# A change to a kernel

A Trainium2 kernel in raw Bass. Each change is traced through the code before it is run; then its result is given, and at the end why.

## The inputs

The reference program's inputs, by name, type and shape:

~~~text
x: float32 [1, 256, 512]
ctx_1024: float32 [1, 25088, 512]
L0_xattn_Wq_c: float32 [512, 512]
L0_xattn_bq_c: float32 [512]
L0_xattn_Wk_s: float32 [512, 512]
L0_xattn_bk_s: float32 [512]
L0_xattn_Wv_s: float32 [512, 512]
L0_xattn_bv_s: float32 [512]
L0_xattn_Wq_s: float32 [512, 512]
L0_xattn_bq_s: float32 [512]
L0_xattn_Wk_c: float32 [512, 512]
L0_xattn_bk_c: float32 [512]
L0_xattn_Wv_c: float32 [512, 512]
L0_xattn_bv_c: float32 [512]
L0_xattn_Wg: float32 [512, 1024]
L0_xattn_bg: float32 [512]
L0_attn_Wq: float32 [512, 1024]
L0_attn_bq: float32 [1024]
L0_attn_Wk: float32 [512, 1024]
L0_attn_bk: float32 [1024]
L0_attn_Wv: float32 [512, 1024]
L0_attn_bv: float32 [1024]
L0_attn_Wo: float32 [1024, 512]
L0_ffn_gate_w: float32 [512, 32]
L0_ffn_shared_gate_w: float32 [512, 1024]
L0_ffn_shared_up_w: float32 [512, 1024]
L0_ffn_shared_down_w: float32 [1024, 512]
L0_ffn_routed_gate_w: float32 [32, 512, 1024]
L0_ffn_routed_up_w: float32 [32, 512, 1024]
L0_ffn_routed_down_w: float32 [32, 1024, 512]
~~~

## The kernel

This version passes the check below. Parts that the changes do not touch are left out, as marked.

~~~python
import concourse.bass as bass
from concourse import mybir
from contextlib import ExitStack
F32 = mybir.dt.float32
F32R = mybir.dt.float32r
BF16 = mybir.dt.bfloat16
I32 = mybir.dt.int32
ACT = mybir.ActivationFunctionType
ALU = mybir.AluOpType
AX_X = mybir.AxisListType.X
P = 128
D = 512
NQ = 256
NK = 25088
HC = D // P
QT = NQ // P
BLK = 512
NB = NK // BLK
# ... lines 19 to 22 left out
DA = NH * DK
# ... lines 24 to 33 left out
XSCALE = float(D) ** -0.5
# ... lines 35 to 38 left out
assert NB * BLK == NK and NB % 2 == 1 and (E + 1) % RING == 0 and NSEL == HC * P
class Chain:
    def __init__(self, eng, sem):
        self.eng, self.sem, self.n, self.i, self.per = eng, sem, 0, None, 0
    def __call__(self, ins):
        self.n += 1
        ins.then_inc(self.sem, 1)
        self.eng.wait_ge(self.sem, self.n if self.i is None else self.i * self.per + self.n)
# ... lines 47 to 51 left out
def perceiver_layer(nc, a):
    with ExitStack() as ctx:
        LOW = 16512
        RINGB = 81888
        WB = D * FI * 4 // P
        def at(name, shape, dt, offset):
            return nc.alloc_sbuf_tensor_at(name, shape, dt, offset=offset)
        cursor = [LOW]
        def place(name, shape, dt=F32):
# ... lines 61 to 63 left out
            t = at(name, shape, dt, cursor[0])
            cursor[0] += (size + 31) // 32 * 32
            assert cursor[0] <= RINGB, (name, cursor[0])
            return t
        ident = place("ident", [P, P])
# ... lines 69 to 76 left out
        x = place("x", [P, QT, D])
# ... lines 78 to 81 left out
        rows = place("rows", [P, 5 * D])
        shared_low = cursor[0]
        acc = place("acc", [P, QT, D])
# ... lines 85 to 87 left out
        q_hi = place("q_hi", [P, HC, NQ], F32R)
        q_lo = place("q_lo", [P, HC, NQ], F32R)
        s2c = place("s2c", [P, QT, D])
        gate2 = place("gate2", [P, QT, D])
        w_gate2 = place("w_gate2", [P, HC, D])
        w_gate1 = at("w_gate1", [P, HC, D], F32, cursor[0] - HC * D * 4)
        acc_t = at("acc_t", [P, HC, NQ], F32, shared_low + 1 * 4096)
# ... lines 95 to 101 stand in the diff
        qpad = place("qpad", [P, AC, 2, NQ])
        k_t = place("k_t", [P, AC, NQ])
        va = place("va", [P, QT, DA])
        cursor[0] = small
        y = place("y", [P, QT, D])
        y_t = place("y_t", [P, HC, NQ])
        gsel = place("gsel", [P, QT, E, SLOT])
# ... lines 109 to 116 left out
        dd = place("dd", [P, D])
        scat_at = cursor[0]
        scat = place("scat", [P, NQ])
        slot_rep = at("slot_rep", [P, QT, P], F32, scat_at)
        cmp = at("cmp", [P, E, OV], F32, small + 4096 * 2 + 8192)
# ... lines 122 to 126 left out
        counts, extra, before, upto0, upto1 = (place(n, [P, E])[:, :] for n in
                                               ("counts", "extra", "before", "upto0", "upto1"))
# ... lines 129 to 132 left out
        tok = place("tok", [P, 10 * QT])
        maxlog, tscale, eidm, rank, passes, tile_no, rem, is_more, s_first, s_more = (
            tok[:, k * QT:(k + 1) * QT] for k in range(10))
        kb = HC * BLK * 4
        nat = [at(f"nat{k}", [P, KT, D], F32, RINGB + k * kb) for k in range(2)]
        ctt = [at(f"ctt{k}", [P, HC, BLK], F32, RINGB + (2 + k) * kb) for k in range(2)]
        nat_hi = [at(f"nat_hi{k}", [P, KT, D], F32R, RINGB + (4 + k) * kb) for k in range(2)]
# ... lines 140 to 155 stand in the diff
        pavg = at("pavg", [P, QT, NQ], F32, o)
        pavg_t = at("pavg_t", [P, QT, NQ], F32, o + 2048)
        bias2 = at("bias2", [P, NQ], F32, o + 4096)
        bqs_rep = at("bqs_rep", [P, HC, P], F32, o + 5120)
        o = RINGB + 12 * kb
        w_qc, w_ks, w_kc, w_qs, w_vc, sel_t = (at(n, [P, HC, D], F32, o + k * kb) for k, n in
                                              enumerate(("w_qc", "w_ks", "w_kc", "w_qs", "w_vc", "sel_t")))
        w_vs = at("w_vs", [P, HC, D], F32, RINGB + 3 * kb)
        w_q = at("w_q", [P, HC, DA], F32, RINGB + 2 * 3 * WB)
        w_k = at("w_k", [P, HC, DA], F32, RINGB + (2 * 3 + 1) * WB)
        w_v = at("w_v", [P, HC, DA], F32, RINGB + (2 * 3 + 2) * WB)
        w_o = at("w_o", [P, AC, D], F32, RINGB + 2 * 3 * WB)
        o_t = at("o_t", [P, AC, NQ], F32, RINGB + (2 * 3 + 1) * WB)
        patt = at("patt", [P, HB, 384], F32, RINGB + (2 * 3 + 1) * WB + 8192)
        patt_t = at("patt_t", [P, 2, 384], F32, RINGB + (2 * 3 + 2) * WB)
        wg = [at(f"wg{k}", [P, HC, FI], F32, RINGB + 3 * k * WB) for k in range(RING)]
        wu = [at(f"wu{k}", [P, HC, FI], F32, RINGB + (3 * k + 1) * WB) for k in range(RING)]
        wd = [at(f"wd{k}", [P, IC, D], F32, RINGB + (3 * k + 2) * WB) for k in range(RING)]
        ps = ctx.enter_context(nc.psum_tensor("ps", [P, 8, 512], F32))
        def bank(k, n=1):
            return ps[:, k, :] if n == 1 else ps[:, k:k + n, :]
        b_qc, b_kc, b_ks, b_qs = cols[:, 0:4], cols[:, 4:8], cols[:, 8:12], cols[:, 12:16]
        b_q, b_k = cols[:, 16:24], cols[:, 24:32]
        r_vc, r_vs, r_g, r_v = rows[:, 0:D], rows[:, D:2 * D], rows[:, 2 * D:3 * D], rows[:, 3 * D:5 * D]
        names = """
        x_loaded cols_loaded rows_loaded wqc_loaded wks_loaded wkc_loaded wqs_loaded wvc_loaded sel_loaded
        wg2_loaded wg1_loaded wvs_loaded nat_loaded0 nat_loaded1 ctt_loaded0 ctt_loaded1 watt_loaded wo_loaded
        gw_loaded0 gw_loaded1 gw_loaded2 uw_loaded0 uw_loaded1 uw_loaded2 dw_loaded0 dw_loaded1 dw_loaded2
        wr_loaded out_stored
        consts_made pool_step dve_step act_step
        var_ready sd_ready
        xn_ready ct_in_psum ct_lo_ready ct_hi_ready qc_in_psum qc_ready kc_in_psum kc_ready qk_in_psum cb_in_psum
        qhi_ready qlo_ready rep_ready bias2_in_psum bias2_ready kq_in_psum kq_ready vc_in_psum vc_ready
        sc2_in_psum sc2_taken neg2_ready p2_ready pavg_ready pavgt_in_psum pavgt_ready s2ct_in_psum s2ct_ready
# ... lines 190 to 196 stand in the diff
        y_ready yt_in_psum yt_ready logits_in_psum maxlog_ready token_scale_ready onehot_ready ranks_in_psum
        sh_gate_in_psum sh_up_in_psum sh_silu_ready sh_h_ready sh_down_done
        gsel_ready gather_in_psum gather_ready slotrep_ready slotrow_in_psum slotrow_ready
        xg_ready gate_done silu_ready up_done h_ready ht_in_psum ht_ready down_done d_ready scat_ready
        scatter_done overflow_known out_ready
        """.split()
        s = {n: ctx.enter_context(nc.semaphore(n)) for n in names}
# ... lines 204 to 210 left out
        stats, mv, rstd = cell(0, 12), cell(12, 4), cell(16, 2)
        cb, mrun, nbias, dmax = cell(18, 2), [cell(20, 2), cell(22, 2)], [cell(24, 2), cell(26, 2)], cell(28, 2)
        bmax, alpha, rsum, lrun = cell(30, 2), [cell(32, 2), cell(34, 2)], [cell(36, 2), cell(38, 2)], cell(40, 2)
        lrec, max2, neg2, sum2, rec2 = cell(42, 2), cell(44, 4), cell(48, 4), cell(52, 4), cell(80, 4)
# ... lines 215 to 218 left out
        def chunks(w, n=P):
            return w.rearrange("(c p) n -> p c n", p=n)
        @block.sync
        def _(sp):
            sp.dma_start(x[:, :, :], a["x"].rearrange("a (t p) d -> p (a t) d", p=P)).then_inc(s["x_loaded"], 16)
            sp.dma_start(cols[:, :], a["bias_cols"]).then_inc(s["cols_loaded"], 16)
            sp.dma_start(w_router[:, :, :], chunks(a["w_router"])).then_inc(s["wr_loaded"], 16)
            for dst, src, sem in ((w_qc, a["w_qc_t"], s["wqc_loaded"]), (w_kc, a["w_kc_t"], s["wkc_loaded"]),
                                  (w_ks, a["w_ks"], s["wks_loaded"]), (w_qs, a["w_qs"], s["wqs_loaded"])):
                sp.dma_start(dst[:, :, :], chunks(src)).then_inc(sem, 16)
            sp.dma_start(rows[:, :], a["bias_rows"].partition_broadcast(P)).then_inc(s["rows_loaded"], 16)
            def load_block(b, par):
                first = b * BLK
                sp.dma_start(ctt[par][:, :, :], chunks(a["ctx_t"])[:, :, bass.ds(first, BLK)]).then_inc(ctt_loaded[par], 16)
                sp.dma_start(nat[par][:, :, :], a["ctx_rows"][bass.ds(first, BLK), :].rearrange("(t p) d -> p t d", p=P)
                             ).then_inc(nat_loaded[par], 16)
            sp.dma_start(w_vc[:, :, :], chunks(a["w_vc_t"])).then_inc(s["wvc_loaded"], 16)
            sp.dma_start(sel_t[:, :, :], chunks(a["sel_t"])).then_inc(s["sel_loaded"], 16)
# ... lines 237 to 254 stand in the diff
            sp.wait_ge(s["ctt_hi_ready"], NB - 1)
            sp.wait_ge(s["ctt_lo_ready"], NB - 1)
            sp.dma_start(w_vs[:, :, :], chunks(a["w_vs_t"])).then_inc(s["wvs_loaded"], 16)
            def load_expert(k, g, u, d):
                sp.dma_start(wg[k][:, :, :], g).then_inc(gw_loaded[k], 16)
                sp.dma_start(wu[k][:, :, :], u).then_inc(uw_loaded[k], 16)
                sp.dma_start(wd[k][:, :, :], d).then_inc(dw_loaded[k], 16)
            def expert_weights(e):
# ... lines 263 to 269 stand in the diff
            sp.dma_start(w_o[:, :, :], chunks(a["w_o"])).then_inc(s["wo_loaded"], 16)
            sp.wait_ge(s["ao_in_psum"], 2)
            load_expert(2, *expert_weights(1))
            def next_expert(e, k):
                g, u, d = expert_weights(e)
                sp.wait_ge(s["gate_done"], e - 2)
                sp.dma_start(wg[k][:, :, :], g).then_inc(gw_loaded[k], 16)
# ... lines 277 to 289 left out
            with sp.Fori(1, (E - 2) // RING) as g:
# ... lines 291 to 294 left out
            with sp.If(more > 0):
                with sp.Fori(0, OV) as o:
# ... lines 297 to 307 left out
        def _(pool):
            step = Chain(pool, s["pool_step"])
            step(pool.memset(ident[:, :], 0.0))
            step(pool.affine_select(out=ident[:, :], in_=ident[:, :], compare_op=ALU.not_equal, fill=1.0, base=0,
# ... lines 312 to 319 left out
            step(pool.memset(upper[:, :], 1.0))
            step(pool.affine_select(out=upper[:, :], in_=upper[:, :], compare_op=ALU.is_gt, fill=0.0, base=0,
                                    pattern=[[1, P]], channel_multiplier=-1))
            step(pool.iota(iota32i[:, :], pattern=[[1, SLOT]], base=0, channel_multiplier=0))
            step(pool.tensor_copy(iota32[:, :], iota32i[:, :]))
            for j in range(JG):
                step(pool.iota(slot_tab_i[j * SLOT:(j + 1) * SLOT, :], pattern=[[SLOT, E + OV]], base=0,
# ... lines 327 to 333 stand in the diff
            mm = pe.matmul
            def transposes(src, dst, sem, rows_n=QT, cols_n=HC):
                for t in range(rows_n):
# ... lines 337 to 342 stand in the diff
                for o in range(n_out):
                    for c in range(HC):
                        last = mm(out[:, o, :], w[:, c, o * P:(o + 1) * P], act[:, c, :], start=(c == 0), stop=(c == HC - 1))
                    if per:
                        last.then_inc(sem, 1)
                if not per:
                    last.then_inc(sem, 1)
# ... lines 350 to 360 left out
            def transpose_probs(b):
                pe.wait_ge(s["exp_ready"], b + 1)
                for q in range(QT):
                    for t in range(KT):
                        last = pe.transpose(ps[:, 4 + q, t * P:(t + 1) * P], pexp[:, q, t * P:(t + 1) * P], ident[:, :])
                last.then_inc(s["pt_in_psum"], 1)
            def products(b, par):
# ... lines 368 to 371 left out
                pe.wait_ge(s["acc_ready"], b + 1)
# ... lines 373 to 381 left out
            transposes(xn, by_chunk(0), s["ct_in_psum"])
# ... lines 383 to 385 left out
            weight_stationary(by_chunk(2), w_qc, c_t, HC, s["qc_in_psum"])
            pe.wait_ge(s["wkc_loaded"], 16)
            weight_stationary(by_chunk(4), w_kc, c_t, HC, s["kc_in_psum"])
            pe.wait_ge(s["qc_ready"], 1)
            pe.wait_ge(s["wks_loaded"], 16)
            weight_stationary(by_chunk(6), w_ks, qc_t, HC, s["qk_in_psum"])
# ... lines 392 to 399 left out
            weight_stationary(by_chunk(2), w_qs, kc_t, HC, s["kq_in_psum"])
# ... lines 401 to 413 left out
            out = by_chunk(0)
# ... lines 415 to 422 left out
            pe.wait_ge(s["pavgt_ready"], 1)
            out = by_chunk(0)
            for o in range(HC):
                for c in range(QT):
                    last = mm(out[:, o, :], vc[:, c, o * P:(o + 1) * P], pavg_t[:, c, :], start=(c == 0), stop=(c == QT - 1))
            last.then_inc(s["s2ct_in_psum"], 1)
            for t in range(QT):
# ... lines 430 to 442 stand in the diff
                for par in (1, 0):
                    b = i * 2 + (1 if par else 2)
                    scores(b, par)
# ... lines 446 to 469 stand in the diff
            k_bank = [6, 6, 7, 7, 0, 0, 1, 1]
            for o in range(AC):
                for c in range(HC):
                    last = mm(ps[:, k_bank[o], (o % 2) * NQ:(o % 2 + 1) * NQ], w_k[:, c, o * P:(o + 1) * P], a_t[:, c, :],
                              start=(c == 0), stop=(c == HC - 1))
                last.then_inc(s["ka_in_psum"], 1)
            pe.wait_ge(s["qa_evac_act"], AC)
            pe.wait_ge(s["qa_evac_dve"], AC)
            for t in range(QT):
                for n in range(2):
                    for c in range(HC):
                        last = mm(ps[:, 2 + 2 * t + n, :], a_t[:, c, t * P:(t + 1) * P], w_v[:, c, n * D:(n + 1) * D],
# ... lines 482 to 491 left out
            def head_transposes(h):
                pe.wait_ge(s["aprob_ready"], h + 1)
                for k in range(3):
                    last = pe.transpose(ps[:, h % 2, k * P:(k + 1) * P], patt[:, h % HB, k * P:(k + 1) * P], ident[:, :])
                last.then_inc(s["apt_in_psum"], 1)
# ... lines 497 to 503 left out
                mm(o[:, 0:P], va0, patt_t[:, h % 2, 0:P], start=True, stop=True)
                mm(o[:, P:NQ], va0, patt_t[:, h % 2, P:2 * P], start=True, stop=False)
                last = mm(o[:, P:NQ], va1, patt_t[:, h % 2, 2 * P:3 * P], start=False, stop=True)
                if half:
                    last.then_inc(s["aot_in_psum"], 1)
            pe.wait_ge(s["ka_ready"], AC)
            pe.wait_ge(s["va_ready"], 4)
# ... lines 511 to 519 stand in the diff
            pe.wait_ge(s["aot_ready"], AC)
            pe.wait_ge(s["wo_loaded"], 16)
            for t in range(QT):
# ... lines 523 to 530 stand in the diff
                for c in range(HC):
                    last = mm(ps[:, 6, t * E:(t + 1) * E], y_t[:, c, t * P:(t + 1) * P], w_router[:, c, :],
                              start=(c == 0), stop=(c == HC - 1))
            last.then_inc(s["logits_in_psum"], 1)
            pe.wait_ge(gw_loaded[0], 16)
            for i in range(IC):
                if i >= 4:
                    pe.wait_ge(s["sh_silu_ready"], i - 3)
                for c in range(HC):
                    last = mm(ps[:, i % 4, 0:NQ], wg[0][:, c, i * P:(i + 1) * P], y_t[:, c, :], start=(c == 0), stop=(c == HC - 1))
# ... lines 541 to 548 left out
                if i == IC - 2:
                    pe.wait_ge(s["slotrep_ready"], 1)
                    for t in range(QT):
                        last_t = pe.transpose(ps[:, 7, t * P:(t + 1) * P], slot_rep[:, t, :], ident[:, :])
                    last_t.then_inc(s["slotrow_in_psum"], 1)
            def tokens_to_slots(half):
                src_all = gsel_ov if half == 2 else gsel[:, :, half * 16:(half + 1) * 16, :]
                pe.wait_ge(s["gsel_ready"], half + 1)
                for c in range(HC):
                    for t in range(QT):
                        src = src_all[:, t, :, :].rearrange("p e s -> p (e s)")
                        last = mm(ps[:, c, 0:src.shape[1]], y[:, t, c * P:(c + 1) * P], src, start=(t == 0), stop=(t == QT - 1))
# ... lines 561 to 563 left out
            def expert(n, k, rnd, first=False):
# ... lines 565 to 578 left out
                for m in range(2):
                    last = pe.transpose(ps[:, 2, m * P:(m + 1) * P], hh[:, m * P:(m + 1) * P], ident[:, :])
# ... lines 581 to 602 left out
            for i in range(IC):
                if i >= 4:
                    pe.wait_ge(s["sh_h_ready"], i - 3)
                for c in range(HC):
                    last = mm(ps[:, i % 4, 0:NQ], wu[0][:, c, i * P:(i + 1) * P], y_t[:, c, :], start=(c == 0), stop=(c == HC - 1))
# ... lines 608 to 617 left out
            with pe.Fori(0, (E - 2) // RING) as g:
# ... lines 619 to 622 left out
            with pe.If(more > 0):
                tokens_to_slots(2)
                pe.wait_ge(s["gather_ready"], 3 * HC)
                with pe.Fori(0, OV) as o:
                    expert(o + E, 0, o * 16 + 16 * ((E - 2) // RING + 2))
        @block.scalar
        def _(act):
# ... lines 630 to 633 left out
            def columns_hi(b, par, sixteens):
                act.wait_ge(ctt_loaded[par], sixteens)
                act.activation(ctt_hi[par][:, :, :], ctt[par][:, :, :], ACT.Copy).then_inc(s["ctt_hi_ready"], 1)
            def rows_hi(b, par, sixteens):
                act.wait_ge(nat_loaded[par], sixteens)
                act.activation(nat_hi[par][:, :, :], nat[par][:, :, :], ACT.Copy).then_inc(s["nat_hi_ready"], 1)
            def probs_hi(b):
                act.wait_ge(s["pt_in_psum"], b + 1)
                act.activation(pt_hi[:, :, :, :].rearrange("p q t n -> p q (t n)"), bank(4, 2), ACT.Copy
                               ).then_inc(s["pt_hi_ready"], 1)
            def exps(b, par):
# ... lines 645 to 648 left out
                last.then_inc(s["exp_ready"], 1)
# ... lines 650 to 660 left out
            act.activation(c_t[:, 2:4, :], ps[:, 1, :].rearrange("p (c n) -> p c n", n=NQ), ACT.Copy).then_inc(s["ct_hi_ready"], 1)
# ... lines 662 to 668 left out
            act.activation(q_hi[:, :, :], bank(6, 2).rearrange("p b (h n) -> p (b h) n", n=NQ), ACT.Copy,
                           scale=XSCALE).then_inc(s["qhi_ready"], 1)
            act.wait_ge(s["kq_in_psum"], 1)
            act.activation(kq_t[:, :, :], bank(2, 2).rearrange("p b (h n) -> p (b h) n", n=NQ), ACT.Copy).then_inc(s["kq_ready"], 1)
            columns_hi(0, 0, 16)
            act.wait_ge(s["neg2_ready"], 1)
            for t in range(4):
                last = act.activation(sc2[:, t, :], sc2[:, t, :], ACT.Exp, bias=neg2[:, t:t + 1], scale=XSCALE,
                                      accum_out=sum2[:, t:t + 1])
            last.then_inc(s["p2_ready"], 1)
            act.wait_ge(s["pavgt_in_psum"], 1)
            act.activation(pavg_t[:, :, :], ps[:, 4, :].rearrange("p (c n) -> p c n", n=NQ), ACT.Copy).then_inc(s["pavgt_ready"], 1)
# ... lines 681 to 687 stand in the diff
                two_blocks(i)
            two_blocks((NB - 1) // 2 - 1, last=True)
# ... lines 690 to 702 stand in the diff
                act.activation(qpad[0:DK, o, 0, :], ps[0:DK, 2 + o // 2, (o % 2) * NQ:(o % 2 + 1) * NQ], ACT.Identity,
                               bias=b_q[0:DK, o:o + 1]).then_inc(s["qa_evac_act"], 1)
                act.activation(qpad[DK:P, o, 1, :], ps[DK:P, 2 + o // 2, (o % 2) * NQ:(o % 2 + 1) * NQ], ACT.Identity,
                               bias=b_q[DK:P, o:o + 1]).then_inc(s["qa_evac_dve"], 1)
            for h in range(NH):
                act.wait_ge(s["abias_ready"], h + 1)
                o, m = ps[:, head_bank[h % HB], :], h % HB
                act.activation(patt[:, m, 0:P], o[:, 0:P], ACT.Exp, bias=aneg[m][:, 0:1], scale=ASCALE,
                               accum_out=asum[m][:, 0:1])
                act.activation(patt[:, m, P:3 * P], o[:, P:3 * P], ACT.Exp, bias=aneg[m][:, 1:2], scale=ASCALE,
                               accum_out=asum[m][:, 1:2]).then_inc(s["aexp_ready"], 1)
                if h >= 1:
                    act.wait_ge(s["apt_in_psum"], h)
                    act.activation(patt_t[:, (h - 1) % 2, :], ps[:, (h - 1) % 2, 0:3 * P], ACT.Copy).then_inc(s["apt_ready"], 1)
            act.wait_ge(s["apt_in_psum"], NH)
# ... lines 718 to 724 stand in the diff
                act.wait_ge(s["sh_gate_in_psum"], i + 1)
                act.activation(h_t[:, i, :], ps[:, i % 4, 0:NQ], ACT.Silu).then_inc(s["sh_silu_ready"], 1)
            def slots_out(half):
                w = OV * SLOT if half == 2 else 512
                for c in range(HC):
                    act.wait_ge(s["gather_in_psum"], half * HC + c + 1)
                    act.activation(xg_all[:, c, half * 512:half * 512 + w], ps[:, c, 0:w], ACT.Copy).then_inc(s["gather_ready"], 1)
                act.wait_ge(s["gather_ready"], (half + 1) * HC)
            def gather(n):
                act.activation(xg[:, :, :], xg_all[:, :, bass.ds(n * SLOT, SLOT)], ACT.Copy).then_inc(s["xg_ready"], 1)
            def expert(n, more=True):
# ... lines 736 to 738 left out
                act.activation(hh_t[:, :, :].rearrange("p m n -> p (m n)"), ps[:, 2, 0:2 * P], ACT.Copy).then_inc(s["ht_ready"], 1)
# ... lines 740 to 746 left out
            with act.Fori(0, (E - 2) // RING - 1) as g:
# ... lines 748 to 752 left out
            more = act.value_load(eo_i[0:1, 7:8], min_val=0, max_val=OV)
            with act.If(more > 0):
                slots_out(2)
                gather(E)
                with act.Fori(0, OV - 1) as o:
                    expert(o + E)
                expert(E + OV - 1, more=False)
# ... lines 760 to 772 stand in the diff
                step(dve.tensor_tensor(newt, rstd, rstd, ALU.mult))
                step(dve.tensor_tensor(newt, newt, var, ALU.mult))
                step(dve.tensor_scalar(newt, newt, -0.5, 1.5, ALU.mult, ALU.add))
                step(dve.tensor_tensor(rstd, rstd, newt, ALU.mult))
                for t in range(QT):
                    dve.tensor_scalar(dst[:, t, :], x[:, t, :], mv[:, 2 * t:2 * t + 1], rstd[:, t:t + 1],
                                      ALU.subtract, ALU.mult).then_inc(ready, 1)
                dve.wait_ge(ready, QT)
            def columns_lo(b, par):
                dve.wait_ge(s["ctt_hi_ready"], b + 1)
                dve.tensor_tensor(ctt_lo[par][:, :, :], ctt[par][:, :, :], ctt_hi[par][:, :, :].bitcast(F32),
                                  ALU.subtract).then_inc(s["ctt_lo_ready"], 1)
            def rows_lo(b, par):
                dve.wait_ge(s["nat_hi_ready"], b + 1)
                dve.tensor_tensor(nat_lo[par][:, :, :], nat[par][:, :, :], nat_hi[par][:, :, :].bitcast(F32),
                                  ALU.subtract).then_inc(s["nat_lo_ready"], 1)
            def probs_lo(b):
                dve.wait_ge(s["pt_hi_ready"], b + 1)
                dve.tensor_tensor(pt_lo[:, :, :, :].rearrange("p q t n -> p q (t n)"), bank(4, 2),
                                  pt_hi[:, :, :, :].rearrange("p q t n -> p q (t n)").bitcast(F32),
                                  ALU.subtract).then_inc(s["pt_lo_ready"], 1)
            def block_max(b, par):
                dve.wait_ge(s["scores_ready"], b + 1)
                step(dve.reduce_max(bmax, bank(2 * (1 - par), 2), AX_X))
                step(dve.tensor_tensor(bmax, bmax, cb, ALU.add))
                step(dve.tensor_tensor(mrun[par], mrun[1 - par], bmax, ALU.max))
                dve.tensor_tensor(nbias[par], cb, mrun[par], ALU.subtract)
                dve.tensor_tensor(dmax, mrun[1 - par], mrun[par], ALU.subtract).then_inc(s["bias_ready"], 1)
            def accumulate(b, par):
                dve.wait_ge(s["pv_in_psum"], b + 1)
                dve.wait_ge(s["alpha_ready"], b + 1)
                for q in range(QT):
                    dve.scalar_tensor_tensor(acc[:, q, :], acc[:, q, :], alpha[par][:, q:q + 1], ps[:, 6 + q, :],
                                             ALU.mult, ALU.add)
                step(dve.tensor_tensor(lrun, lrun, alpha[par], ALU.mult))
# ... lines 808 to 813 stand in the diff
            dve.wait_ge(s["cols_loaded"], 16)
            dve.wait_ge(s["consts_made"], 1)
            for c in range(HC):
                last = dve.tensor_scalar(bqs_rep[:, c, :], ones[:, :], b_qs[:, c:c + 1], None, ALU.mult)
            last.then_inc(s["rep_ready"], 1)
            dve.wait_ge(s["qc_in_psum"], 1)
            for c in range(HC):
                last = dve.tensor_scalar(qc_t[:, c, :], ps[:, 2 + c // 2, (c % 2) * NQ:(c % 2 + 1) * NQ], b_qc[:, c:c + 1],
                                         None, ALU.add)
# ... lines 823 to 825 left out
            step(dve.tensor_scalar(cb, ps[:, 0, 0:2], XSCALE, None, ALU.mult))
            dve.scalar_tensor_tensor(q_lo[:, :, :].rearrange("p c n -> p (c n)"), bank(6, 2).rearrange("p b n -> p (b n)"),
                                     XSCALE, q_hi[:, :, :].bitcast(F32).rearrange("p c n -> p (c n)"),
                                     ALU.mult, ALU.subtract).then_inc(s["qlo_ready"], 1)
# ... lines 830 to 833 left out
            for t in range(QT):
                last = dve.tensor_tensor(vc[:, t, :], ps[:, 4 + t, :], r_vc, ALU.add)
            last.then_inc(s["vc_ready"], 1)
            columns_lo(0, 0)
            dve.wait_ge(s["sc2_in_psum"], 1)
            dve.wait_ge(s["bias2_ready"], 1)
            for t in range(4):
                last = dve.tensor_tensor(sc2[:, t, :], ps[:, t // 2, (t % 2) * NQ:(t % 2 + 1) * NQ], bias2[:, :], ALU.add)
# ... lines 842 to 844 left out
            dve.tensor_scalar(neg2, max2, -XSCALE, None, ALU.mult).then_inc(s["neg2_ready"], 1)
            dve.wait_ge(s["p2_ready"], 1)
            step(dve.reciprocal(rec2, sum2))
            step(dve.tensor_scalar(rec2, rec2, 0.5, None, ALU.mult))
            for t in range(QT):
                step(dve.tensor_scalar(pavg[:, t, :], sc2[:, 2 + t, :], rec2[:, 2 + t:3 + t], None, ALU.mult))
                last = dve.scalar_tensor_tensor(pavg[:, t, :], sc2[:, t, :], rec2[:, t:t + 1], pavg[:, t, :], ALU.mult, ALU.add)
            last.then_inc(s["pavg_ready"], 1)
            dve.memset(lrun, 0.0)
            step(dve.memset(mrun[1], LOWEST))
            block_max(0, 0)
            dve.wait_ge(s["s2ct_in_psum"], 1)
# ... lines 857 to 868 stand in the diff
                    probs_lo(b - 1)
                    rows_lo(b, par)
                    dve.wait_ge(s["alpha_ready"], b)
                    block_max(b, par)
                    if par or not last:
                        columns_lo(b + 1, 1 - par)
                    accumulate(b - 1, 1 - par)
            with dve.Fori(0, (NB - 1) // 2 - 1) as i:
                step.enter(i, 8)
                two_blocks(i)
            step.leave((NB - 1) // 2 - 1)
            two_blocks((NB - 1) // 2 - 1, last=True)
# ... lines 881 to 907 stand in the diff
                dve.tensor_scalar(k_t[:, o, :], ps[:, k_bank[o], (o % 2) * NQ:(o % 2 + 1) * NQ], b_k[:, o:o + 1], None,
                                  ALU.add).then_inc(s["ka_ready"], 1)
            for n in range(4):
                dve.wait_ge(s["va_in_psum"], n + 1)
                dve.tensor_tensor(va[:, n // 2, (n % 2) * D:(n % 2 + 1) * D], ps[:, 2 + n, :], r_v[:, (n % 2) * D:(n % 2 + 1) * D],
                                  ALU.add).then_inc(s["va_ready"], 1)
            def head_max(h):
# ... lines 915 to 918 left out
                dve.tensor_scalar(aneg[m], amax[m], -ASCALE, None, ALU.mult).then_inc(s["abias_ready"], 1)
            def head_norm(h):
# ... lines 921 to 923 left out
                dve.tensor_scalar(patt[:, m, 0:P], patt[:, m, 0:P], arec[m][:, 0:1], None, ALU.mult)
                dve.tensor_scalar(patt[:, m, P:3 * P], patt[:, m, P:3 * P], arec[m][:, 1:2], None, ALU.mult
# ... lines 926 to 932 left out
                if h + 2 < NH:
                    head_max(h + 2)
                head_norm(h)
                if h >= 4 and h % 2 == 0:
                    pair_out((h - 4) // 2)
            pair_out(AC - 2)
            pair_out(AC - 1)
# ... lines 940 to 948 stand in the diff
            dve.wait_ge(s["maxlog_ready"], 1)
            wide = [P, QT, E]
            step(dve.tensor_tensor(onehot[:, :, :], logits[:, :, :], maxlog.unsqueeze(2).to_broadcast(wide), ALU.is_equal))
            step(dve.tensor_scalar(iota_m[:, :], iota32[:, :], float(-E), None, ALU.add))
            step(dve.tensor_tensor(logits[:, :, :], onehot[:, :, :], iota_m[:, :].unsqueeze(1).to_broadcast(wide), ALU.mult))
            step(dve.tensor_reduce(eidm, logits[:, :, :], axis=AX_X, op=ALU.min))
            dve.tensor_tensor(onehot[:, :, :], iota_m[:, :].unsqueeze(1).to_broadcast(wide),
# ... lines 956 to 958 left out
            for t in range(QT):
                step(dve.tensor_scalar(y[:, t, :], y[:, t, :], tscale[:, t:t + 1], None, ALU.mult))
            dve.wait_ge(s["ranks_in_psum"], 1)
            step(dve.tensor_tensor(logits[:, :, :], ps[:, 6, 64:128].rearrange("p (t e) -> p t e", e=E), onehot[:, :, :], ALU.mult))
            step(dve.tensor_reduce(rank, logits[:, :, :], axis=AX_X, op=ALU.add))
            step(dve.tensor_tensor(rank_hot[:, :, :], iota32[:, :].unsqueeze(1).to_broadcast(wide),
                                   rank.unsqueeze(2).to_broadcast(wide), ALU.is_equal))
            def selection(half):
                for t in range(QT):
                    last = dve.tensor_tensor(gsel[:, t, half * 16:(half + 1) * 16, :],
                                             onehot[:, t, half * 16:(half + 1) * 16].unsqueeze(2).to_broadcast([P, 16, SLOT]),
                                             rank_hot[:, t, :].unsqueeze(1).to_broadcast([P, 16, SLOT]), ALU.mult)
                last.then_inc(s["gsel_ready"], 1)
            step(dve.tensor_scalar(thr, iota32[:, 0:OV], float(SLOT), float(SLOT), ALU.mult, ALU.add))
# ... lines 973 to 975 left out
            step(dve.tensor_reduce(extra, cmp[:, :, :], axis=AX_X, op=ALU.add))
            step(dve.tensor_copy(pre[0], extra))
            for n in range(5):
                u, v, d = pre[n % 2], pre[1 - n % 2], 1 << n
                step(dve.tensor_copy(v[:, 0:d], u[:, 0:d]))
                step(dve.tensor_tensor(v[:, d:E], u[:, d:E], u[:, 0:E - d], ALU.add))
# ... lines 982 to 986 left out
            step(dve.tensor_reduce(passes, cmp_t, axis=AX_X, op=ALU.add))
            step(dve.tensor_tensor(logits[:, :, :], onehot[:, :, :], before.unsqueeze(1).to_broadcast(wide), ALU.mult))
            step(dve.tensor_reduce(tile_no, logits[:, :, :], axis=AX_X, op=ALU.add))
            step(dve.scalar_tensor_tensor(tile_no, tile_no, -1.0, passes, ALU.add, ALU.add))
            step(dve.scalar_tensor_tensor(rem, passes, float(-SLOT), rank, ALU.mult, ALU.add))
            step(dve.tensor_scalar(is_more, passes, 1.0, None, ALU.min))
            step(dve.scalar_tensor_tensor(s_first, eidm, float(SLOT), rank, ALU.mult, ALU.add))
            step(dve.tensor_scalar(s_first, s_first, float(SLOT * E), None, ALU.add))
            step(dve.scalar_tensor_tensor(s_more, tile_no, float(SLOT), rem, ALU.mult, ALU.add))
            step(dve.tensor_scalar(s_more, s_more, float(SLOT * E), None, ALU.add))
            step(dve.tensor_tensor(s_more, s_more, s_first, ALU.subtract))
            step(dve.tensor_tensor(s_more, s_more, is_more, ALU.mult))
            step(dve.tensor_tensor(s_first, s_first, s_more, ALU.add))
            for t in range(QT):
                last = dve.tensor_scalar(slot_rep[:, t, :], ones[:, :], s_first[:, t:t + 1], None, ALU.mult)
# ... lines 1002 to 1006 left out
            def expert(n):
                dve.wait_ge(s["silu_ready"], n + 1)
                dve.wait_ge(s["up_done"], n + 1)
                dve.tensor_tensor(hh[:, :], sg[:, :], ps[:, 1, 0:GW], ALU.mult).then_inc(s["h_ready"], 1)
# ... lines 1011 to 1017 left out
            for i in range(IC):
                dve.wait_ge(s["sh_up_in_psum"], i + 1)
                dve.wait_ge(s["sh_silu_ready"], i + 1)
                dve.tensor_tensor(h_t[:, i, :], h_t[:, i, :], ps[:, i % 4, 0:NQ], ALU.mult).then_inc(s["sh_h_ready"], 1)
# ... lines 1022 to 1024 left out
            step(dve.tensor_reduce(eo[:, 0:OV], cmp_oe, axis=AX_X, op=ALU.add))
# ... lines 1026 to 1029 left out
            step(dve.tensor_tensor(tsel, tsel, is_more.unsqueeze(2).to_broadcast(tw), ALU.mult))
            step(dve.tensor_tensor(rank_hot[:, :, :], iota32[:, :].unsqueeze(1).to_broadcast(wide),
                                   rem.unsqueeze(2).to_broadcast(wide), ALU.is_equal))
            for t in range(QT):
                last = dve.tensor_tensor(gsel_ov[:, t, :, :], tsel[:, t, :].unsqueeze(2).to_broadcast([P, OV, SLOT]),
                                         rank_hot[:, t, :].unsqueeze(1).to_broadcast([P, OV, SLOT]), ALU.mult)
            last.then_inc(s["gsel_ready"], 1)
            with dve.Fori(0, (E - 2) // RING) as g:
# ... lines 1038 to 1040 left out
            with dve.If(more > 0):
                with dve.Fori(0, OV) as o:
# ... lines 1043 to 1045 left out
            for t in range(QT):
                dve.tensor_tensor(x[:, t, :], x[:, t, :], ps[:, 4 + t, :], ALU.add).then_inc(s["out_ready"], 1)
def kernel(**inputs):
# ... lines 1049 to 1052 left out
    ctx = g["ctx_1024"].reshape(NK, D)
# ... lines 1054 to 1057 left out
    arrays = dict(
        x=g["x"], ctx_rows=ctx, ctx_t=ctx.T, sel_t=near.T,
        w_qc_t=g["L0_xattn_Wq_c"].T, w_kc_t=g["L0_xattn_Wk_c"].T, w_vc_t=g["L0_xattn_Wv_c"].T,
        w_vs_t=g["L0_xattn_Wv_s"].T, w_g_t=g["L0_xattn_Wg"].T, w_ks=g["L0_xattn_Wk_s"], w_qs=g["L0_xattn_Wq_s"],
# ... lines 1062 to 1064 left out
        w_q=g["L0_attn_Wq"], w_k=g["L0_attn_Wk"], w_v=g["L0_attn_Wv"], w_o=g["L0_attn_Wo"],
# ... lines 1066 to 1072 left out
    aps["out"] = nc.dram_tensor("out", (1, NQ, D), F32, kind="ExternalOutput").ap()
# ... lines 1074 to 1076 left out
~~~

## The check

Each version is built for the chip and then run in the instruction-level simulator with its race detector on. The run must end, and the outputs must be finite and agree with the reference within bounds. A version can fail by a data race, a semaphore race, a deadlock, NaN or inf, wrong values, a read of memory that it has not written, or a refusal by the build. The simulator fills memory that was never written with NaN and refuses most reads of bytes that still belong to an earlier tile.

## Change 1, to the kernel above

~~~diff
--- before.py
+++ after.py
@@ -95,7 +95,6 @@
         c2s = at("c2s", [P, QT, D], F32, shared_low + 2 * 4096)
         c2s_t = at("c2s_t", [P, HC, NQ], F32, shared_low + 3 * 4096)
         gate = at("gate", [P, QT, D], F32, shared_low + 4 * 4096)
-        accn = at("accn", [P, QT, D], F32, shared_low + 5 * 4096)
         cursor[0] = shared_low
         an = place("an", [P, QT, D])
         a_t = place("a_t", [P, HC, NQ])
@@ -140,16 +139,16 @@
         nat_lo = [at(f"nat_lo{k}", [P, KT, D], F32R, RINGB + (6 + k) * kb) for k in range(2)]
         ctt_hi = [at(f"ctt_hi{k}", [P, HC, BLK], F32R, RINGB + (8 + k) * kb) for k in range(2)]
         ctt_lo = [at(f"ctt_lo{k}", [P, HC, BLK], F32R, RINGB + (10 + k) * kb) for k in range(2)]
-        o = RINGB + 5 * kb
+        o = RINGB + 9 * kb
         xn = at("xn", [P, QT, D], F32, o)
         c_t = at("c_t", [P, HC, NQ], F32, o + 4096)
-        o = RINGB + 7 * kb
+        o = RINGB + 11 * kb
         qc_t = at("qc_t", [P, HC, NQ], F32, o)
         kc_t = at("kc_t", [P, HC, NQ], F32, o + 4096)
-        o = RINGB + 9 * kb
+        o = RINGB + 5 * kb
         kq_t = at("kq_t", [P, HC, NQ], F32, o)
         vc = at("vc", [P, QT, D], F32, o + 4096)
-        o = RINGB + 11 * kb
+        o = RINGB + 7 * kb
         sc2 = at("sc2", [P, 4, NQ], F32, o)
         s2c_t = at("s2c_t", [P, HC, NQ], F32, o + 4096)
         o = RINGB + 4 * kb
@@ -190,7 +189,7 @@
         s2c_in_psum s2c_ready gate2_in_psum gate2_ready
         nat_hi_ready nat_lo_ready ctt_hi_ready ctt_lo_ready scores_ready bias_ready exp_ready alpha_ready
         pt_in_psum pt_hi_ready pt_lo_ready pv_in_psum acc_ready
-        accn_ready acct_in_psum acct_ready c2s_in_psum c2s_ready c2st_in_psum c2st_ready gate1_in_psum z_ready
+        acct_in_psum acct_ready c2s_in_psum c2s_ready c2st_in_psum c2st_ready gate1_in_psum z_ready
         gate_ready an_ready at_in_psum at_ready qpad_zero qa_in_psum qa_evac_act qa_evac_dve ka_in_psum ka_ready
         va_in_psum va_ready
         as_in_psum abias_ready aexp_ready aprob_ready apt_in_psum apt_ready aot_in_psum aot_ready ao_in_psum
@@ -237,18 +236,19 @@
             load_block(0, 0)
             sp.dma_start(w_gate2[:, :, :], chunks(a["w_g_t"][D:2 * D, :])).then_inc(s["wg2_loaded"], 16)
             load_block(1, 1)
-            sp.wait_ge(s["gate2_in_psum"], 1)
-            sp.dma_start(w_gate1[:, :, :], chunks(a["w_g_t"][0:D, :])).then_inc(s["wg1_loaded"], 16)
-            sp.dma_start(w_k[:, :, :], chunks(a["w_k"])).then_inc(s["watt_loaded"], 16)
-            sp.dma_start(w_v[:, :, :], chunks(a["w_v"])).then_inc(s["watt_loaded"], 16)
-            sp.dma_start(w_q[:, :, :], chunks(a["w_q"])).then_inc(s["watt_loaded"], 16)
             def next_block(b, par):
                 sp.wait_ge(s["ctt_hi_ready"], b - 1)
                 sp.wait_ge(s["ctt_lo_ready"], b - 1)
                 sp.wait_ge(s["nat_hi_ready"], b - 1)
                 sp.wait_ge(s["nat_lo_ready"], b - 1)
                 load_block(b, par)
-            with sp.Fori(0, (NB - 3) // 2) as i:
+            next_block(2, 0)
+            sp.wait_ge(s["gate2_in_psum"], 1)
+            sp.dma_start(w_gate1[:, :, :], chunks(a["w_g_t"][0:D, :])).then_inc(s["wg1_loaded"], 16)
+            for b, dst, src in ((3, w_k, "w_k"), (4, w_v, "w_v"), (5, w_q, "w_q")):
+                next_block(b, b % 2)
+                sp.dma_start(dst[:, :, :], chunks(a[src])).then_inc(s["watt_loaded"], 16)
+            with sp.Fori(2, (NB - 3) // 2) as i:
                 next_block(i * 2 + 2, 0)
                 next_block(i * 2 + 3, 1)
             next_block(NB - 1, 0)
@@ -263,7 +263,7 @@
                 return (a["r_gate"][bass.ds(e, 1)].rearrange("a (c p) n -> p (a c) n", p=P),
                         a["r_up"][bass.ds(e, 1)].rearrange("a (c p) n -> p (a c) n", p=P),
                         a["r_down"][bass.ds(e, 1)].rearrange("a (c p) n -> p (a c) n", p=P))
-            sp.wait_ge(s["c2s_in_psum"], 1)
+            sp.wait_ge(s["c2s_in_psum"], QT)
             load_expert(0, chunks(a["s_gate"]), chunks(a["s_up"]), chunks(a["s_down"]))
             load_expert(1, *expert_weights(0))
             sp.wait_ge(s["qa_in_psum"], AC)
@@ -327,7 +327,7 @@
                                channel_multiplier=1))
             pool.tensor_copy(slot_tab[:, :], slot_tab_i[:, :]).then_inc(s["consts_made"], 1)
             pool.wait_ge(s["an_ready"], QT)
-            pool.wait_ge(s["gate1_in_psum"], 1)
+            pool.wait_ge(s["gate1_in_psum"], QT)
             pool.memset(qpad[:, :, :, :], 0.0).then_inc(s["qpad_zero"], 1)
         @block.tensor
         def _(pe):
@@ -337,6 +337,12 @@
                     for c in range(cols_n):
                         last = pe.transpose(dst[:, c, t * P:(t + 1) * P], src[:, t, c * P:(c + 1) * P], ident[:, :])
                 last.then_inc(sem, 1)
+            def transpose_tiles(src, ready, sem):
+                for t in range(QT):
+                    pe.wait_ge(ready, t + 1)
+                    for c in range(HC):
+                        last = pe.transpose(ps[:, t, c * P:(c + 1) * P], src[:, t, c * P:(c + 1) * P], ident[:, :])
+                    last.then_inc(sem, 1)
             def by_chunk(k, n=HC):
                 return ps[:, k:k + n // 2, :].rearrange("p b (h n) -> p (b h) n", n=NQ)
             def weight_stationary(out, w, act, n_out, sem, per=False):
@@ -430,13 +436,14 @@
                 for c in range(QT):
                     last = mm(ps[:, 6 + t, :], pavg_t[:, c, t * P:(t + 1) * P], vc[:, c, :], start=(c == 0), stop=(c == QT - 1))
             last.then_inc(s["s2c_in_psum"], 1)
-            transpose_probs(0)
             pe.wait_ge(s["s2ct_ready"], 1)
+            pe.wait_ge(s["exp_ready"], 1)
             pe.wait_ge(s["wg2_loaded"], 16)
             for t in range(QT):
                 for c in range(HC):
                     last = mm(ps[:, 2 + t, :], s2c_t[:, c, t * P:(t + 1) * P], w_gate2[:, c, :], start=(c == 0), stop=(c == HC - 1))
             last.then_inc(s["gate2_in_psum"], 1)
+            transpose_probs(0)
             pe.wait_ge(s["s2c_ready"], 1)
             pe.wait_ge(s["gate2_ready"], 1)
             with pe.Fori(0, (NB - 1) // 2) as i:
@@ -446,24 +453,26 @@
                     products(b - 1, 1 - par)
                     transpose_probs(b)
             products(NB - 1, 0)
-            pe.wait_ge(s["accn_ready"], 1)
-            transposes(accn, by_chunk(0), s["acct_in_psum"])
+            pe.wait_ge(s["acc_ready"], NB + 1)
+            transposes(acc, by_chunk(0), s["acct_in_psum"])
             pe.wait_ge(s["acct_ready"], 2)
             pe.wait_ge(s["wvs_loaded"], 16)
             for t in range(QT):
                 for c in range(HC):
                     last = mm(ps[:, 2 + t, :], acc_t[:, c, t * P:(t + 1) * P], w_vs[:, c, :], start=(c == 0), stop=(c == HC - 1))
-            last.then_inc(s["c2s_in_psum"], 1)
-            pe.wait_ge(s["c2s_ready"], 1)
-            transposes(c2s, by_chunk(4), s["c2st_in_psum"])
-            pe.wait_ge(s["c2st_ready"], 2)
+                last.then_inc(s["c2s_in_psum"], 1)
+            for t in range(QT):
+                pe.wait_ge(s["c2s_ready"], t + 1)
+                for c in range(HC):
+                    last = pe.transpose(ps[:, 4 + t, c * P:(c + 1) * P], c2s[:, t, c * P:(c + 1) * P], ident[:, :])
+                last.then_inc(s["c2st_in_psum"], 1)
             pe.wait_ge(s["wg1_loaded"], 16)
             for t in range(QT):
+                pe.wait_ge(s["c2st_ready"], t + 1)
                 for c in range(HC):
                     last = mm(ps[:, 6 + t, :], c2s_t[:, c, t * P:(t + 1) * P], w_gate1[:, c, :], start=(c == 0), stop=(c == HC - 1))
-            last.then_inc(s["gate1_in_psum"], 1)
-            pe.wait_ge(s["an_ready"], QT)
-            transposes(an, by_chunk(0), s["at_in_psum"])
+                last.then_inc(s["gate1_in_psum"], 1)
+            transpose_tiles(an, s["an_ready"], s["at_in_psum"])
             pe.wait_ge(s["at_ready"], 2)
             pe.wait_ge(s["watt_loaded"], 48)
             weight_stationary(by_chunk(2, AC), w_q, a_t, AC, s["qa_in_psum"], per=True)
@@ -511,9 +520,9 @@
             for h in range(HB - 1):
                 head_scores(h)
             for h in range(NH):
-                head_transposes(h)
                 if h + HB - 1 < NH:
                     head_scores(h + HB - 1)
+                head_transposes(h)
                 if h:
                     head_products(h - 1)
             head_products(NH - 1)
@@ -523,8 +532,7 @@
                 for c in range(AC):
                     last = mm(ps[:, 2 + t, :], o_t[:, c, t * P:(t + 1) * P], w_o[:, c, :], start=(c == 0), stop=(c == AC - 1))
                 last.then_inc(s["ao_in_psum"], 1)
-            pe.wait_ge(s["y_ready"], QT)
-            transposes(y, by_chunk(0), s["yt_in_psum"])
+            transpose_tiles(y, s["y_ready"], s["yt_in_psum"])
             pe.wait_ge(s["yt_ready"], 2)
             pe.wait_ge(s["wr_loaded"], 16)
             for t in range(QT):
@@ -681,7 +689,6 @@
             exps(0, 0)
             act.wait_ge(s["s2c_in_psum"], 1)
             act.activation(s2c[:, :, :], bank(6, 2), ACT.Copy).then_inc(s["s2c_ready"], 1)
-            act.wait_ge(s["gate2_in_psum"], 1)
             columns_hi(1, 1, 16)
             rows_hi(0, 0, 16)
             with act.Fori(0, (NB - 1) // 2 - 1) as i:
@@ -690,13 +697,16 @@
             probs_hi(NB - 1)
             act.wait_ge(s["acct_in_psum"], 1)
             act.activation(acc_t[:, 0:2, :], ps[:, 0, :].rearrange("p (c n) -> p c n", n=NQ), ACT.Copy).then_inc(s["acct_ready"], 1)
-            act.wait_ge(s["c2st_in_psum"], 1)
-            act.activation(c2s_t[:, 0:2, :], ps[:, 4, :].rearrange("p (c n) -> p c n", n=NQ), ACT.Copy).then_inc(s["c2st_ready"], 1)
-            act.wait_ge(s["z_ready"], 1)
-            act.activation(gate[:, :, :], gate[:, :, :], ACT.Sigmoid).then_inc(s["gate_ready"], 1)
+            for t in range(QT):
+                act.wait_ge(s["c2st_in_psum"], t + 1)
+                act.activation(c2s_t[:, :, t * P:(t + 1) * P], ps[:, 4 + t, :].rearrange("p (c n) -> p c n", n=P), ACT.Copy
+                               ).then_inc(s["c2st_ready"], 1)
+            for t in range(QT):
+                act.wait_ge(s["z_ready"], t + 1)
+                act.activation(gate[:, t, :], gate[:, t, :], ACT.Sigmoid).then_inc(s["gate_ready"], 1)
             deviation(1)
             act.wait_ge(s["at_in_psum"], 1)
-            act.activation(a_t[:, 0:2, :], ps[:, 0, :].rearrange("p (c n) -> p c n", n=NQ), ACT.Copy).then_inc(s["at_ready"], 1)
+            act.activation(a_t[:, :, 0:P], ps[:, 0, :].rearrange("p (c n) -> p c n", n=P), ACT.Copy).then_inc(s["at_ready"], 1)
             act.wait_ge(s["qpad_zero"], 1)
             for o in range(AC):
                 act.wait_ge(s["qa_in_psum"], o // 2 * 2 + 2)
@@ -718,7 +728,7 @@
             act.activation(patt_t[:, 1, :], ps[:, 1, 0:3 * P], ACT.Copy).then_inc(s["apt_ready"], 1)
             deviation(2)
             act.wait_ge(s["yt_in_psum"], 1)
-            act.activation(y_t[:, 0:2, :], ps[:, 0, :].rearrange("p (c n) -> p c n", n=NQ), ACT.Copy).then_inc(s["yt_ready"], 1)
+            act.activation(y_t[:, :, 0:P], ps[:, 0, :].rearrange("p (c n) -> p c n", n=P), ACT.Copy).then_inc(s["yt_ready"], 1)
             act.wait_ge(s["maxlog_ready"], 1)
             act.activation(tscale, maxlog, ACT.Sigmoid).then_inc(s["token_scale_ready"], 1)
             for i in range(IC):
@@ -760,13 +770,10 @@
         @block.vector
         def _(dve):
             step = Chain(dve, s["dve_step"])
+            def row_stats(t):
+                step(dve.bn_stats(stats[:, 6 * t:6 * t + 6], x[:, t, :]))
+                step(dve.bn_aggr(mv[:, 2 * t:2 * t + 2], stats[:, 6 * t:6 * t + 6]))
             def layernorm(k, dst, ready):
-                for t in range(QT):
-                    last = dve.bn_stats(stats[:, 6 * t:6 * t + 6], x[:, t, :])
-                step(last)
-                for t in range(QT):
-                    last = dve.bn_aggr(mv[:, 2 * t:2 * t + 2], stats[:, 6 * t:6 * t + 6])
-                step(last)
                 dve.tensor_scalar(var, mv[:, 1:4:2], EPS, None, ALU.add).then_inc(s["var_ready"], 1)
                 dve.wait_ge(s["sd_ready"], k + 1)
                 step(dve.reciprocal(rstd, sd))
@@ -808,6 +815,8 @@
                 dve.tensor_tensor(lrun, lrun, rsum[par], ALU.add).then_inc(s["acc_ready"], 1)
                 dve.wait_ge(s["acc_ready"], b + 2)
             dve.wait_ge(s["x_loaded"], 16)
+            for t in range(QT):
+                row_stats(t)
             layernorm(0, xn, s["xn_ready"])
             dve.wait_ge(s["ct_in_psum"], 1)
             dve.tensor_copy(c_t[:, 0:2, :], ps[:, 0, :].rearrange("p (c n) -> p c n", n=NQ)).then_inc(s["ct_lo_ready"], 1)
@@ -857,12 +866,12 @@
             dve.tensor_copy(s2c_t[:, :, :], bank(0, 2).rearrange("p b (h n) -> p (b h) n", n=NQ)).then_inc(s["s2ct_ready"], 1)
             dve.memset(acc[:, :, :], 0.0).then_inc(s["acc_ready"], 1)
             dve.wait_ge(s["acc_ready"], 1)
+            columns_lo(1, 1)
+            rows_lo(0, 0)
             dve.wait_ge(s["gate2_in_psum"], 1)
             for t in range(QT):
                 last = dve.tensor_tensor(gate2[:, t, :], ps[:, 2 + t, :], r_g, ALU.add)
             last.then_inc(s["gate2_ready"], 1)
-            columns_lo(1, 1)
-            rows_lo(0, 0)
             def two_blocks(i, last=False):
                 for par in (1, 0):
                     b = i * 2 + (1 if par else 2)
@@ -881,27 +890,26 @@
             probs_lo(NB - 1)
             accumulate(NB - 1, 0)
             step(dve.reciprocal(lrec, lrun))
-            for q in range(QT):
-                last = dve.tensor_scalar(accn[:, q, :], acc[:, q, :], lrec[:, q:q + 1], None, ALU.mult)
-            last.then_inc(s["accn_ready"], 1)
             dve.wait_ge(s["acct_in_psum"], 1)
             dve.tensor_copy(acc_t[:, 2:4, :], ps[:, 1, :].rearrange("p (c n) -> p c n", n=NQ)).then_inc(s["acct_ready"], 1)
-            dve.wait_ge(s["c2s_in_psum"], 1)
-            for t in range(QT):
-                last = dve.tensor_tensor(c2s[:, t, :], ps[:, 2 + t, :], r_vs, ALU.add)
-            last.then_inc(s["c2s_ready"], 1)
-            dve.wait_ge(s["c2st_in_psum"], 1)
-            dve.tensor_copy(c2s_t[:, 2:4, :], ps[:, 5, :].rearrange("p (c n) -> p c n", n=NQ)).then_inc(s["c2st_ready"], 1)
+            for t in range(QT):
+                dve.wait_ge(s["c2s_in_psum"], t + 1)
+                dve.scalar_tensor_tensor(c2s[:, t, :], ps[:, 2 + t, :], lrec[:, t:t + 1], r_vs, ALU.mult, ALU.add
+                                         ).then_inc(s["c2s_ready"], 1)
+            dve.wait_ge(s["c2st_in_psum"], QT)
             step(dve.tensor_tensor(x[:, :, :], x[:, :, :], s2c[:, :, :], ALU.add))
             step(dve.tensor_tensor(c2s[:, :, :], c2s[:, :, :], s2c[:, :, :], ALU.subtract))
-            dve.wait_ge(s["gate1_in_psum"], 1)
-            dve.tensor_tensor(gate[:, :, :], bank(6, 2), gate2[:, :, :], ALU.add).then_inc(s["z_ready"], 1)
-            dve.wait_ge(s["gate_ready"], 1)
-            step(dve.tensor_tensor(c2s[:, :, :], c2s[:, :, :], gate[:, :, :], ALU.mult))
-            step(dve.tensor_tensor(x[:, :, :], x[:, :, :], c2s[:, :, :], ALU.add))
+            for t in range(QT):
+                dve.wait_ge(s["gate1_in_psum"], t + 1)
+                dve.tensor_tensor(gate[:, t, :], ps[:, 6 + t, :], gate2[:, t, :], ALU.add).then_inc(s["z_ready"], 1)
+            for t in range(QT):
+                dve.wait_ge(s["gate_ready"], t + 1)
+                step(dve.tensor_tensor(c2s[:, t, :], c2s[:, t, :], gate[:, t, :], ALU.mult))
+                step(dve.tensor_tensor(x[:, t, :], x[:, t, :], c2s[:, t, :], ALU.add))
+                row_stats(t)
             layernorm(1, an, s["an_ready"])
-            dve.wait_ge(s["at_in_psum"], 1)
-            dve.tensor_copy(a_t[:, 2:4, :], ps[:, 1, :].rearrange("p (c n) -> p c n", n=NQ)).then_inc(s["at_ready"], 1)
+            dve.wait_ge(s["at_in_psum"], 2)
+            dve.tensor_copy(a_t[:, :, P:2 * P], ps[:, 1, :].rearrange("p (c n) -> p c n", n=P)).then_inc(s["at_ready"], 1)
             k_bank = [6, 6, 7, 7, 0, 0, 1, 1]
             for o in range(AC):
                 dve.wait_ge(s["ka_in_psum"], o // 2 * 2 + 2)
@@ -940,9 +948,10 @@
             for t in range(QT):
                 dve.wait_ge(s["ao_in_psum"], t + 1)
                 step(dve.tensor_tensor(x[:, t, :], x[:, t, :], ps[:, 2 + t, :], ALU.add))
+                row_stats(t)
             layernorm(2, y, s["y_ready"])
-            dve.wait_ge(s["yt_in_psum"], 1)
-            dve.tensor_copy(y_t[:, 2:4, :], ps[:, 1, :].rearrange("p (c n) -> p c n", n=NQ)).then_inc(s["yt_ready"], 1)
+            dve.wait_ge(s["yt_in_psum"], 2)
+            dve.tensor_copy(y_t[:, :, P:2 * P], ps[:, 1, :].rearrange("p (c n) -> p c n", n=P)).then_inc(s["yt_ready"], 1)
             dve.wait_ge(s["logits_in_psum"], 1)
             step(dve.tensor_copy(logits[:, :, :], ps[:, 6, 0:QT * E].rearrange("p (t e) -> p t e", e=E)))
             dve.reduce_max(maxlog, logits[:, :, :], AX_X).then_inc(s["maxlog_ready"], 1)
~~~

### Trace

1. Hunks in order.
- Layout: `accn` removed (shared_low+5*4096). `xn`/`c_t` move to RINGB+9kb, `qc_t`/`kc_t` to +11kb, `kq_t`/`vc` to +5kb, `sc2`/`s2c_t` to +7kb.
- Semaphores: `accn_ready` removed.
- sync: `next_block(2, 0)` is issued early; `w_gate1`, `w_k`, `w_v`, `w_q` loads are spread over blocks 3 to 5; Fori starts at 2. The `c2s_in_psum` wait becomes QT.
- pool: `gate1_in_psum` wait QT.
- PE: new `transpose_tiles` (banks 0, 1); `transpose_probs(0)` after the gate2 matmuls; tail counts per tile; head order swapped.
- act: wait on `gate2_in_psum` dropped; per-tile copies.
- dve: `row_stats`; `columns_lo(1,1)` and `rows_lo(0,0)` before the gate2 evacuation; lrec folded into c2s; per-tile tail.

2. Sizes. kb = 4*512*4 = 8192 bytes. D*FI*4/P = WB; with DA, w_q is 4*1024*4 = 16384 bytes (AC=8, DK=64). The w_q, w_k, w_v addresses are RINGB + 6WB, 7WB, 8WB. If WB = 16384 (FI=1024, IC=8), w_q is at RINGB+12kb, w_k +14kb, w_v +16kb, each 2kb long. Block buffers occupy 0..12kb. The setup weights sit at 12kb + k*kb: w_qc 12, w_ks 13, w_kc 14, w_qs 15, w_vc 16, sel_t 17. So w_q overwrites w_qc and w_ks, w_k overwrites w_kc and w_qs, w_v overwrites w_vc and sel_t.

3. Are those readers done before the new loads? The loads still follow `sp.wait_ge(s["gate2_in_psum"], 1)`. That increment rides on the last gate2 matmul, and PE matmuls complete in program order, so all setup matmuls are done. w_gate1 overlays the last `place` before it, w_gate2, whose reader is also gate2. Closed by that wait.

4. New setup overlays against block buffers. nat0 0, nat1 1, ctt0 2, ctt1 3, nat_hi0 4, nat_hi1 5, nat_lo0 6, nat_lo1 7, ctt_hi0 8, ctt_hi1 9, ctt_lo0 10, ctt_lo1 11. Thus xn/c_t is on ctt_hi1, qc_t/kc_t on ctt_lo1, kq_t/vc on nat_hi1, sc2/s2c_t on nat_lo1, and pavg, pavg_t, bias2, bqs_rep on nat_hi0.

5. ctt_hi1 is first written by act `columns_hi(1, 1, 16)`, now without the gate2 wait. The act order before it is exps(0,0), then `act.wait_ge(s["s2c_in_psum"], 1)`. c_t readers are qc, kc and vc matmuls, all before s2c in PE order; xn's are the first transposes. DVE writes to xn precede via `xn_ready`; act's c_t write is its own earlier one, consumed by matmuls that waited. Closed by the s2c wait.

6. nat_hi0 is written by `rows_hi(0, 0, 16)`. pavg_t is read by the s2c matmuls, pavg by the pavg transposes; bias2 is read on DVE by the sc2 add, before neg2, which act waited for. bqs_rep is read by early matmuls. All are before `s2c_in_psum`. Closed.

7. ctt_lo1 is written by DVE `columns_lo(1, 1)` after `ctt_hi_ready` ≥ 2. qc_t/kc_t readers are PE matmuls for qk, kq and those in lines left out; act reached columns_hi(1) after s2c_in_psum, so these ended. Transitive order holds. nat_lo0 at 6kb has no setup overlay. Formerly s2c_t's 11kb was ctt_lo1, which forced the gate2 wait; s2c_t is now on nat_lo1.

8. nat_lo1 first write: `rows_lo(1, 1)`, executed in two_blocks. The visible form is `rows_lo(b, par)` with b=1, par=1, after DVE waited `gate2_in_psum`. s2c_t is read by gate2 matmuls. Closed. nat_hi1 is written by act `rows_hi(1,1)` inside act's two_blocks (left out). Its overlays are kq_t and vc; vc's last reader is the s2c matmuls, kq_t's the earlier sc2 ones. Closed by act's s2c wait.

9. ctt_hi count: act issues columns_hi(0), columns_hi(1); nat_hi: rows_hi(0). `next_block(2, 0)` waits counts of b-1 = 1 on ctt_hi, ctt_lo, nat_hi, nat_lo. nat_lo reaches 1 at rows_lo(0,0). Is that behind gate2? DVE now runs rows_lo before its gate2 wait, needing only act's copies. sync then waits gate2. No cycle there. load_block(2,0) overwrites ctt0 and nat0, read by block 0 hi and lo copies; count 1 covers exactly these.

10. Loop: does `next_block(3,1)` happen for b=3 with counts 2, then b=4 with par 0 and b=5 par 1. `for b, dst, src in ((3, ...), (4, ...), (5, ...))`. Fori(2, (NB-3)//2): NB=49, bound 23; i=2 gives blocks 6, 7; i=22 gives 46, 47; then next_block(48,0). All of 2..48 occur once. Waits of the form i*2+2-1 at i=2 give 5, correct for block 6.

11. PSUM in the gate2 region. gate2 writes banks 2 and 3. scores(b,par) uses bank(2*(1-par),2): block 0 uses banks 2, 3. Those scores are read by block_max(0,0) on DVE and exps on act. PE now waits `exp_ready` 1 before gate2, where previously transpose_probs(0) supplied that wait. The DVE read precedes the bias that act needs. Closed by `pe.wait_ge(s["exp_ready"], 1)`.

12. transpose_probs(0) writes banks 4 and 5 after gate2. Prior contents are vc (evacuated) and pavg transposes at bank 4, evacuated before `pavgt_ready`. PE first reaches scores(1,1) in banks 0, 1 after s2c_ready and gate2_ready; s2c_t was copied before. Does DVE need pt early? `probs_lo` first comes in two_blocks. Does act's two_blocks begin with something PE cannot give? PE's gate2 depends on s2ct_ready and exp_ready, neither downstream of act's loop.

13. Could gate2 deadlock with wg2? That load precedes `load_block(1,1)` on sync. columns_hi(1) needs load 1, which sync issues without any wait. Fine. DVE: columns_lo(1,1) waits ctt_hi 2, rows_lo waits nat_hi 1; act reaches both after exps(0,0) and s2c. PE gives s2c before waiting s2ct. No cycle.

14. DMA semaphores: `columns_hi(1, 1, 16)` on ctt_loaded1. Loads 1 and 3 share this semaphore. Load 3 waits ctt_hi ≥ 2, after act met 16, and nat_hi ≥ 2, after act's wait on nat_loaded1 16. Load 2 on parity 0 waits ctt_hi ≥ 1 and nat_hi ≥ 1, so likewise. The three `watt_loaded` loads are in flight together but only 48 is awaited, the full sum. Closed.

15. Chain count: `step.enter(i, 8)`: per pass, steps are in block_max (3 each) and accumulate (1 each), twice = 8. Unchanged. Row-stat steps lie outside the loop, after `leave` or before it.

16. Normalisation fold. c2s = (acc_t·w_vs)*lrec + r_vs. Row scaling by token commutes with the matmul: tokens are the output partitions, and lrec[:, t] is per token. `lrec` written with step before use. PE waits acc_ready NB+1 = 50: memset 1 plus 49 accumulates. The increment is on lrun's add; acc writes lie before a step wait on DVE: `step(...lrun mult)` waits the later instruction. The next step confirms this by completion: the DVE waits `acc_ready` b+2 itself. `acc_t` and `c2s` sit over buffers whose PE readers precede `acct_in_psum`. The operand `ps[:, 2 + t, :]` is the only PSUM input, so the instruction is legal on VectorE.

17. Per-tile c2s. Transposes put tile t, chunks c into bank 4+t; the copy to `c2s_t[:, :, t*P:(t+1)*P]` regroups with n=P, so layout matches `c2s_t[:, c, t*P...]`. DVE subtracts s2c in place only after `c2st_in_psum` QT, both tiles transposed. PE writing bank 3 or 7 while DVE reads 2 or 6 concerns different banks. Sync's wait of QT covers w_vs reads, as the last matmul of t=1 gives the second count.

18. Gate tiles: act's Sigmoid on tile 1 is disjoint from DVE's tile 0. `row_stats(t)` reads x after a step wait, and each bn op is stepped before `var` reads mv. mv's earlier readers ended by `dve.wait_ge(ready, QT)`. Pool's qpad memset over c2s, c2s_t and gate waits both `an_ready` QT, after all DVE reads, and gate1 QT, after PE's.

19. transpose_tiles(an): tile 0 in bank 0, tile 1 in bank 1. Act copies bank 0 at count 1, DVE bank 1 at count 2; each is filled. PE writes bank 1 while act reads bank 0. `at_ready` reaches 2 from both. `a_t` lies over `acc_t`, read by finished matmuls. The y case is the same, with banks 0, 1 freed by the last `apt_ready` that head_products needs (its wait is left out).

20. Head swap: does head_scores(h+HB-1) overwrite head h-1's bank or let act overwrite its patt slot too early? For h=1 the preceding PE item is head_transposes(0), whose `aprob_ready` ≥ 1 follows head 0's exps. In the middle, h uses `aprob_ready` ≥ h likewise. patt slot (h-1)%HB is rewritten only after scores(h+HB-1) complete, after transposes(h-1) in PE order. At h=0 the bank is the unused HB-th one, and ka_ready/va_ready came before. The last trips issue no scores. The bodies of head_scores and head_bank are left out.

21. Weighing: no fault was found. The riskiest access is the early `columns_hi(1, 1, 16)` over xn/c_t without the gate2 wait, closed by `act.wait_ge(s["s2c_in_psum"], 1)`; next is gate2's write of banks 2, 3, closed by the `exp_ready` wait. The forecast is that the version will pass; left-out bodies keep a small risk of a race.

Verdict before the run: it passes the check (chance of passing: 90 in 100).

### Result

The version passed the check.

## Why change 1 passed

A near version failed with a data race:

~~~text
PsumBankConflict: PSUM bank conflict (core 0): PE WRITE(ps) and the earlier Activation READ(ps) both use PSUM bank 2, partitions 0-31, and nothing orders them: the earlier instruction is Activation instruction #15 and engine PE is only synchronized with Activation instructions through #14.
Prior Instruction I-1701 : ACT Activation wait:S[bias_ready]>=1 out=[dt.float32@pexp_64_set:[[1024, 128], [1, 512]], dt.float32@st_60_set+36:[[100, 128], [1, 1]]] in=[dt.float32@ps_set+1024:[[4096, 128], [1, 512]], dt.float32@st_60_set+24:[[100, 128], [1, 1]], 1, 0] func=ActivationFunctionType.Exp 
[cut]
~~~

From that version to this one:

~~~diff
--- before.py
+++ after.py
@@ -438,4 +438,5 @@
             last.then_inc(s["s2c_in_psum"], 1)
             pe.wait_ge(s["s2ct_ready"], 1)
+            pe.wait_ge(s["exp_ready"], 1)
             pe.wait_ge(s["wg2_loaded"], 16)
             for t in range(QT):
~~~

The easiest place to break was the gate2 matmuls' write into PSUM banks 2 and 3. Block 0's scores are in those banks: `block_max(0, 0)` reads `bank(2 * (1 - par), 2)` with par 0. The activations of `exps(0, 0)` read them too.

The passing kernel ran `transpose_probs(0)` before gate2, and its `pe.wait_ge(s["exp_ready"], b + 1)` kept the order. The change moves that call behind gate2, so the added `pe.wait_ge(s["exp_ready"], 1)` has to do the work.

The near version lacks only this line. Its message names Activation #15, an Exp waiting on `bias_ready` >= 1 and reading `ps_set+1024`. At 512 elements a bank, that is the start of bank 2. PE was synchronized only through #14. The PE write is likely gate2's first matmul, since the PE instruction itself is not printed.

`pe.wait_ge(s["s2ct_ready"], 1)` covers the DVE reader, because the `s2c_t` copy follows `block_max(0, 0)` on the vector queue. It says nothing about ScalarE. `exp_ready` is incremented on the last activation of `exps` that reads the scores.

The rule comes from the message and from the Trainium skill's PSUM page: two engines on one bank and quadrant need an order. The page gives an error and wrong data on trn2 for such overlap. This kernel was not run on a chip.

The trace in hindsight. The forecast was right. Step 11 decided it: it placed block 0's scores in banks 2 and 3, saw that `transpose_probs(0)` had supplied the wait, and closed on the `exp_ready` line that the near version lacks.

Step 1 is false where it spreads the `w_gate1` load over blocks 3 to 5: the diff issues it right after the `gate2_in_psum` wait, before `next_block(3, 1)`, and only `w_k`, `w_v` and `w_q` follow blocks 3, 4 and 5. The completion wait that step 16 refers to is `dve.wait_ge(s["acc_ready"], b + 2)` inside `accumulate`.

Steps 2, 5, 8, 19 and 20 leaned on left-out lines: FI, the vc matmuls, act's `two_blocks`, the last `apt_ready` wait, and `head_scores`. The pass settles these for the check, as it does the early overlay of `xn` and `c_t`. It settles nothing about the chip.

To carry over. When a block that contains a semaphore wait is moved behind other PE work, check every engine that still reads the PSUM banks this work writes. A wait that covers the VectorE reader need not cover the ScalarE reader.
